# A change to a kernel

A Trainium2 kernel in raw Bass. Each change is traced through the code before it is run; then its result is given, and at the end why.

## The inputs

From the reference program:

~~~python
kernel_name = 'mk_seq_preln_d1_jaxref_r4_61c83c'
_drawn_inputs = setup_inputs
def setup_inputs(seed: int=0):
    np.random.seed(seed)
    _w = jnp.asarray
    def _L0_attn_setup():
        import jax, jax.numpy as jnp
        import numpy as np
        D_MODEL = 256
        N_HEADS = 16
        D_HEAD = D_MODEL // N_HEADS
        B, T = (2, 512)
        EPS = 1e-05
        key = jax.random.key(seed)
        ks = jax.random.split(key, 5)
        s = 1.0 / np.sqrt(D_MODEL)
        return {'x': jax.random.normal(ks[0], (B, T, D_MODEL), dtype=jnp.float32), 'W_q': jax.random.normal(ks[1], (D_MODEL, D_MODEL), dtype=jnp.float32) * s, 'W_k': jax.random.normal(ks[2], (D_MODEL, D_MODEL), dtype=jnp.float32) * s, 'W_v': jax.random.normal(ks[3], (D_MODEL, D_MODEL), dtype=jnp.float32) * s, 'W_o': jax.random.normal(ks[4], (D_MODEL, D_MODEL), dtype=jnp.float32) * s, 'gn_weight': jnp.ones((D_MODEL,), dtype=jnp.float32), 'gn_bias': jnp.zeros((D_MODEL,), dtype=jnp.float32)}
    _L0_attn_in = _L0_attn_setup()
    def _L0_ffn_setup():
        import jax, jax.numpy as jnp
        import numpy as np
        E = 8
        TOPK = 2
        PRIME = 11
        HASH_OFF = 7919
        N_SHARED = 1
        key = jax.random.key(seed)
        ks = jax.random.split(key, 8)
        B, T, C, Hs, Hr = (4, 2048, 256, 512, 256)
        sc = lambda k, shape, fan: jax.random.normal(k, shape, jnp.float32) * fan ** (-0.5)
        return {'x': jax.random.normal(ks[0], (B, T, C), jnp.float32), 't_emb': jax.random.normal(ks[1], (B, C), jnp.float32), 'sw1': sc(ks[2], (C, Hs), C), 'sb1': jnp.zeros((Hs,), jnp.float32), 'sw3': sc(ks[3], (C, Hs), C), 'sb3': jnp.zeros((Hs,), jnp.float32), 'sw2': sc(ks[4], (Hs, C), Hs), 'sb2': jnp.zeros((C,), jnp.float32), 'w1': sc(ks[5], (E, C, Hr), C), 'b1': jnp.zeros((E, Hr), jnp.float32), 'w2': sc(ks[6], (E, Hr, C), Hr), 'b2': jnp.zeros((E, C), jnp.float32)}
    _L0_ffn_in = _L0_ffn_setup()
    _d = {'L0_attn_x': _L0_attn_in['x'], 'L0_attn_W_q': _L0_attn_in['W_q'], 'L0_attn_W_k': _L0_attn_in['W_k'], 'L0_attn_W_v': _L0_attn_in['W_v'], 'L0_attn_W_o': _L0_attn_in['W_o'], 'L0_attn_gn_weight': _L0_attn_in['gn_weight'], 'L0_attn_gn_bias': _L0_attn_in['gn_bias'], 'L0_ffn_t_emb': _L0_ffn_in['t_emb'], 'L0_ffn_sw1': _L0_ffn_in['sw1'], 'L0_ffn_sb1': _L0_ffn_in['sb1'], 'L0_ffn_sw3': _L0_ffn_in['sw3'], 'L0_ffn_sb3': _L0_ffn_in['sb3'], 'L0_ffn_sw2': _L0_ffn_in['sw2'], 'L0_ffn_sb2': _L0_ffn_in['sb2'], 'L0_ffn_w1': _L0_ffn_in['w1'], 'L0_ffn_b1': _L0_ffn_in['b1'], 'L0_ffn_w2': _L0_ffn_in['w2'], 'L0_ffn_b2': _L0_ffn_in['b2']}
    _x0 = _d['L0_attn_x']
    _d['L0_attn_x'] = jax.random.normal(jax.random.fold_in(jax.random.key(seed), 1), (4, 1024, 256), dtype=_x0.dtype)
    del _x0
    return _d
def setup_inputs(seed=0):
    import zlib
    import numpy as np
    out = dict(_drawn_inputs(seed))
    spreads = {'L0_attn_gn_weight': (1.0, 0.2),
     'L0_attn_gn_bias': (0.0, 0.1),
     'L0_ffn_sb1': (0.0, 0.375),
     'L0_ffn_sb3': (0.0, 0.393),
     'L0_ffn_sb2': (0.0, 0.1),
     'L0_ffn_b1': (0.0, 0.503),
     'L0_ffn_b2': (0.0, 0.341)}
    factors = {}
    for name, (base, spread) in spreads.items():
        noise = np.random.default_rng([zlib.crc32(name.encode()), seed]).standard_normal(out[name].shape)
        drawn = base * np.exp(spread * noise) if base else spread * noise
        out[name] = jnp.asarray(drawn.astype(out[name].dtype))
    for name, factor in factors.items():
        out[name] = (out[name] * factor).astype(out[name].dtype)
    return out
~~~

## The kernel

This version passes the check below. Parts that the changes do not touch are left out, as marked.

~~~python
from contextlib import ExitStack
import concourse.bass as bass
from concourse import mybir
F32 = mybir.dt.float32
F32R = mybir.dt.float32r
ALU = mybir.AluOpType
ACT = mybir.ActivationFunctionType
P = 128
NBATCH, T, D = 4, 1024, 256
CB = D // P
NH, DH = 16, 16
EPS = 1e-5
SUPER = 256
NSUP = T // SUPER
PARTS = NBATCH * NSUP
TILES = SUPER // P
CH = 64
# ... lines 18 to 20 left out
PAIRS = 4
NE = 8
HS, HR = 512, 256
MS, MR = HS // P, HR // P
HALF = T // 2
# ... lines 26 to 31 stand in the diff
MASK_W = 3 * P + CH + 4
class SplitWeight:
    def __init__(self, nc, ctx, name, shape, lo_first=False):
        if not lo_first:
            self.hi = ctx.enter_context(nc.sbuf_tensor(name + "_hi", shape, F32R))
        with nc.sbuf_tensor(name + "_raw", shape, F32) as self.raw:
            pass
        self.lo = ctx.enter_context(nc.sbuf_tensor(name + "_lo", shape, F32R))
        if lo_first:
            self.hi = ctx.enter_context(nc.sbuf_tensor(name + "_hi", shape, F32R))
# ... lines 42 to 48 stand in the diff
        def sem(name):
            return ctx.enter_context(nc.semaphore(name))
        banks = [ctx.enter_context(nc.psum_tensor(f"bank{i}", [P, 512], F32)) for i in range(8)]
        p_bank, y_bank = banks[0:4], banks[4]
        a_bank, b_bank, c_bank = banks[5:8]
        last_out_bank = (c_bank, p_bank[2], y_bank, p_bank[3])
        h1_bank, h3_bank = (a_bank, p_bank[0]), (b_bank, p_bank[1])
        t2_bank = (b_bank, a_bank, p_bank[0], p_bank[1])
        e_bank, o_bank = (p_bank[2], p_bank[3], a_bank, b_bank), (y_bank, c_bank)
        def sb(name, shape, dt=F32, stack=ctx):
# ... lines 59 to 65 stand in the diff
        minus_half = sb("minus_half", [P, 4])
        ln_st = sb("ln_st", [P, TILES, 6])
        ln_mv = sb("ln_mv", [P, TILES, 2])
# ... lines 69 to 74 left out
        y_st = sb("y_st", [P, GROUPS, NSUP, 6])
# ... lines 76 to 78 left out
        s1b = sb("s1b", [P, MS])
        s3b = sb("s3b", [P, MS])
        r1b = sb("r1b", [P, NE, MR])
        slot_bias = sb("slot_bias", [P, NE, D])
# ... lines 83 to 89 stand in the diff
            xin = [sb_1(f"xin{i}", [P, TILES, D]) for i in range(NSUP)]
            dec = sb_1("dec", [P, 2, GROUPS, SUPER])
            wqkv_split = SplitWeight(nc, phase1, "wqkv", [P, 3, CB, D])
# ... lines 93 to 99 left out
            vexp = [sb_1(f"vexp{i}", [P, CPS, GROUPS * PAIRS, 32]) for i in range(2)]
            pm = [sb_1(f"pm{p}", [P, CPS * GROUPS, CH]) for p in range(PAIRS)]
            yhi, ylo = [None] * 2, [None] * 2
# ... lines 103 to 109 stand in the diff
            wo_hi = sb_1("wo_hi", [P, CB, D], F32R)
# ... lines 111 to 117 stand in the diff
        sil = [sb(f"sil{i}", [P, HALF]) for i in range(2)]
        gf = [sb(f"gf{i}", [P, HALF]) for i in range(3)]
        ghi0 = sb("ghi0", [P, MS, HALF], F32R)
        glo0 = sb("glo0", [P, MS, HALF], F32R)
        xr = sb("xr", [P, NE, D])
        ghi = [ghi0, sb("ghi1", [P, MS, HALF], F32R)]
        glo = [glo0, sb("glo1", [P, MS, HALF], F32R)]
        ehi = [sb(f"ehi{i}", [P, MR, 2 * P], F32R) for i in range(4)]
        elo = [sb(f"elo{i}", [P, MR, 2 * P], F32R) for i in range(4)]
        def const(name):
            return msk[:, slice(*MASK_COLS[name])]
        def slots_of_y():
            return y_bank[:].rearrange("p (g n s) -> p g s n", g=GROUPS, s=NE)
        def expert_buffer(e):
            return 3 if e == NE - 1 else e % 3
        ident, headmean, causal, parity, fade = (const(n) for n in ("ident", "headmean", "causal", "parity", "fade"))
# ... lines 134 to 140 stand in the diff
        ln_stats, ln_aggr, ln_var, ln_rstd, xn_ready = (sem(n) for n in ("ln_stats", "ln_aggr", "ln_var", "ln_rstd", "xn_ready"))
        t_done, xhi_ready, xlo_ready = sem("t_done"), sem("xhi_ready"), sem("xlo_ready")
        q_done, k_done, v_done, kt_done = (sem(n) for n in ("q_done", "k_done", "v_done", "kt_done"))
        qT_ready, kT_ready, keo_ready, v_copied, kexp_copied = (
            sem(n) for n in ("qT_ready", "kT_ready", "keo_ready", "v_copied", "kexp_copied"))
        sc_done, pm_ready, y_done, yhi_ready, ylo_ready, y_stats = (
            sem(n) for n in ("sc_done", "pm_ready", "y_done", "yhi_ready", "ylo_ready", "y_stats"))
        s_done, s_first, s_ready, s_carried = (sem(n) for n in ("s_done", "s_first", "s_ready", "s_carried"))
        gn_aggr, gn_mean, gn_dev, gn_sq, gn_e, gn_var, gn_ve, gn_rstd, gn_a, gn_ma, gn_ready = (
            sem(n) for n in ("gn_aggr", "gn_mean", "gn_dev", "gn_sq", "gn_e", "gn_var", "gn_ve", "gn_rstd", "gn_a", "gn_ma", "gn_ready"))
        wohi_ready, wolo_ready, bb_ready, ob_done, ob_copied, xres_biased, o_done, x1_ready = (
            sem(n) for n in ("wohi_ready", "wolo_ready", "bb_ready", "ob_done", "ob_copied", "xres_biased", "o_done", "x1_ready"))
        ffn_landed = [sem(f"ffn{i}_landed") for i in range(11)]
# ... lines 154 to 165 stand in the diff
        def ffn_piece(i):
            if i < 2:
                return (sw1_split, sw3_split)[i], slice(0, CB)
            if i == 6:
                return sw2_split, slice(0, MS)
            w, n = (w1_split, i - 2) if i < 6 else (w2_split, i - 7)
            return w, slice(2 * n, 2 * n + 2)
        @block.sync
        def _(sp):
            def load_x(h):
# ... lines 176 to 192 stand in the diff
                    at = slice(first, end)
                    sp.dma_start(out[b].rearrange("p (s d) -> p s d", s=NE)[:, at, :], xr[:, at, :]).then_inc(stored, 16)
            def load_xl(b, half):
                at = slice(4 * half, 4 * half + 4)
                sp.dma_start(xl[:, at, :], x1_dram[b].rearrange("p (s d) -> p s d", s=NE)[:, at, :]).then_inc(xl_landed[half], 16)
            load_x(0)
            sp.dma_start(msk[:], masks).then_inc(msk_landed, 16)
            load_x(1)
            sp.dma_start(dec[:], decay).then_inc(dec_landed, 16)
            load_x(2)
            load_x(3)
# ... lines 204 to 246 stand in the diff
                    load_xl(b + 1, half)
                store(b, (4, 8))
                sp.wait_ge(stored, (b + 1) * 32)
                sp.dma_start(xr[:], x1_dram[b + 1]).then_inc(xr_landed, 16)
            store(last, (4, 7, 8))
            sp.wait_ge(stored, last * 32 + 48)
        @block.tensor
        def _(pe):
            def split_product(o, w, x, first=True, last=True):
                n = len(w)
                for c in range(n):
# ... lines 258 to 263 stand in the diff
                if h:
                    pe.wait_ge(qT_ready, h)
                for c in range(CB):
                    for t in range(TILES):
                        mm = nc.tensor.transpose(b_bank[:, c * SUPER + t * P:c * SUPER + (t + 1) * P],
                                                 xin[h % NSUP][:, t, c * P:(c + 1) * P], ident)
                mm.then_inc(t_done, 1)
            def project_v(h):
# ... lines 272 to 275 left out
                for t in range(TILES):
                    w = [(xhi[:, c, t * P:(t + 1) * P], xlo[:, c, t * P:(t + 1) * P]) for c in range(CB)]
                    mm = split_product(a_bank[:, t * D:(t + 1) * D], w, [(wqkv_split.hi[:, 2, c, :], wqkv_split.lo[:, 2, c, :]) for c in range(CB)])
                mm.then_inc(v_done, 1)
            def project_channels(bank, i, done):
                x = [(xhi[:, c, :], xlo[:, c, :]) for c in range(CB)]
                for g in range(GROUPS):
                    w = [(wqkv_split.hi[:, i, c, g * P:(g + 1) * P], wqkv_split.lo[:, i, c, g * P:(g + 1) * P]) for c in range(CB)]
                    mm = split_product(bank[:, g * SUPER:(g + 1) * SUPER], w, x)
                mm.then_inc(done, 1)
# ... lines 286 to 296 left out
            def k_by_tokens(h):
                pe.wait_ge(kT_ready, h + 1)
                for t in range(TILES):
                    for g in range(GROUPS):
                        o = (t * GROUPS + g) * P
                        mm = nc.tensor.transpose(c_bank[:, o:o + P], kT[:, g, t * P:(t + 1) * P], ident)
                mm.then_inc(kt_done, 1)
            def scores(h):
# ... lines 305 to 315 left out
                for c in range(CPS):
                    for g in range(GROUPS):
                        o = (c * GROUPS + g) * CH
                        for p in range(PAIRS):
                            at = slice(32 * p, 32 * p + 32)
                            mm = nc.tensor.matmul(p_bank[p][:, o:o + CH], keo[at, c, g, :, :],
                                                  qT[h % 2][at, g, c * CH:(c + 1) * CH], start=True, stop=True)
                mm.then_inc(sc_done, 1)
            def state_sums(h):
                pe.wait_ge(kexp_copied, h + 1)
                pe.wait_ge(v_copied, h + 1)
                for c in range(CPS):
                    n = 2 - c % 2
                    for g in range(GROUPS):
                        o = (g * CPS + c) * 32
                        for p in range(PAIRS):
                            r = g * PAIRS + p
                            mm = nc.tensor.matmul(a_bank[32 * p:32 * p + 32, o:o + n * 32].rearrange("p (n e) -> p n e", n=n),
# ... lines 334 to 336 left out
            def from_state(h):
# ... lines 338 to 341 left out
                for c in range(first, CPS):
                    for g in range(GROUPS):
                        o = g * SUPER + c * CH
                        for p in range(PAIRS):
                            at = slice(32 * p, 32 * p + 32)
                            nc.tensor.matmul(y_bank[at, o:o + CH], state[h % 2][at, g, c, :], qT[h % 2][at, g, c * CH:(c + 1) * CH],
                                             start=(c == first and g == 0), stop=False, skip_group_check=True)
            def from_scores(h):
                pe.wait_ge(pm_ready, (h + 1) * PAIRS)
                for c in range(CPS):
                    for g in range(GROUPS):
                        o = g * SUPER + c * CH
                        for p in range(PAIRS):
                            mm = nc.tensor.matmul(y_bank[32 * p:32 * p + 32, o:o + CH], vexp[h % 2][:, c, g * PAIRS + p, :],
# ... lines 356 to 363 left out
            def output_bias(b, bank):
                pe.wait_ge(bb_ready, b + 1)
                for c in range(CB):
                    mm = nc.tensor.matmul(bank[:, 0:D], y_bb[:, c, :], wo_raw[:, c, :], start=(c == 0), stop=(c == CB - 1))
                mm.then_inc(ob_done, 1)
            def output(b, j, bank):
# ... lines 370 to 372 left out
                for i in range(2):
                    w = [(yhi[b % 2][:, c, 2 * j + i, :], ylo[b % 2][:, c, 2 * j + i, :]) for c in range(CB)]
                    mm = split_product(bank[:, i * D:(i + 1) * D], w, [(wo_hi[:, c, :], wo_lo[:, c, :]) for c in range(CB)])
                mm.then_inc(o_done, 1)
            def step(h):
                b, s = h // NSUP, h % NSUP
                if h + 1 < PARTS:
                    project_k(h + 1)
                state_sums(h)
                if b and s == 0:
                    pe.wait_ge(pm_ready, h * PAIRS + 1)
                    head_means(b - 1, p_bank[0])
                if h + 1 < PARTS:
                    project_q(h + 1)
                else:
                    transpose_x2(0, 0)
                    pe.wait_ge(pm_ready, h * PAIRS + 1)
                    output(b - 1, 2, p_bank[2])
                from_state(h)
                if h + 1 == PARTS:
                    transpose_x2(0, 1)
                    pe.wait_ge(pm_ready, h * PAIRS + 2)
                    output(b - 1, 3, p_bank[3])
                    for j in (2, 3):
                        pe.wait_ge(pm_ready, h * PAIRS + (j + 1))
                        transpose_x2(0, j)
                if b and s >= 2 and h + 1 < PARTS:
                    from_scores(h)
                if b and s == 0:
                    head_vars(b - 1, p_bank[0])
                if b and s == 1:
                    pe.wait_ge(pm_ready, h * PAIRS + 2)
                    output_bias(b - 1, p_bank[1])
                if b and s >= 2 and h + 1 < PARTS:
                    for j in range(2 * (s - 2), 2 * (s - 2) + 2):
                        pe.wait_ge(pm_ready, h * PAIRS + (j + 1))
                        output(b - 1, j, p_bank[j])
                if not (b and s >= 2) or h + 1 == PARTS:
                    from_scores(h)
                if h + 1 < PARTS:
                    k_by_tokens(h + 1)
                    project_v(h + 1)
                    if h + 2 < PARTS:
                        transpose_x(h + 2)
                    scores(h + 1)
            def transpose_x2(b, j):
                half, c = j // CB, j % CB
                if j == 0 and not (isinstance(b, int) and b == 0):
                    pe.wait_ge(gelu_ready, b * NE)
                if c == 0:
                    pe.wait_ge(xn2_ready, b * 2 + (half + 1))
                for t in range(4):
                    mm = nc.tensor.transpose(t2_bank[j][:, t * P:(t + 1) * P],
                                             xl[:, 4 * half + t, c * P:(c + 1) * P], ident)
                mm.then_inc(t2_done, 1)
            def shared(b, i):
                half, m = i // MS, i % MS
# ... lines 430 to 434 left out
                for w13, bank, done, read in ((sw1_split, h1_bank, h1_done, sil_ready), (sw3_split, h3_bank, h3_done, gf_ready)):
# ... lines 436 to 438 left out
                    split_product(bank[m % 2][:], w, x).then_inc(done, 1)
            def expert(b, q):
# ... lines 441 to 447 left out
                for m in range(MR):
                    w = [(w1_split.hi[:, e, c, m * P:(m + 1) * P], w1_split.lo[:, e, c, m * P:(m + 1) * P]) for c in range(CB)]
                    mm = split_product(e_bank[q % 4][:, m * 2 * P:(m + 1) * 2 * P], w, x)
                mm.then_inc(e_done, 1)
            def slot(b, s):
                if s in (0, 4):
                    pe.wait_ge(glo_ready, b * 8 + (s + 4))
                if s >= 2:
# ... lines 456 to 462 stand in the diff
                    pe.wait_ge(elo_ready, b * NE + (s + 2))
# ... lines 464 to 471 stand in the diff
                for q in range(3, NE):
                    expert(b, q)
                    slot(b, q - 3)
# ... lines 475 to 505 left out
            pe.wait_ge(x1_ready, last * 4)
# ... lines 507 to 521 left out
        def _(act):
# ... lines 523 to 545 left out
            def high_y(h):
                b, s = h // NSUP, h % NSUP
                act.wait_ge(y_done, h + 1)
# ... lines 549 to 551 left out
                nc.scalar.activation(yhi[b % 2][:, :, :, s * n:(s + 1) * n], slots_of_y(), ACT.Copy).then_inc(yhi_ready, 1)
            def high_wo(b):
# ... lines 554 to 558 left out
                for c in range(CB):
                    hi = nc.scalar.activation(wo_hi[:, c, :], wo_raw[:, c, :], ACT.Copy, scale=y_a[:, c:c + 1])
                hi.then_inc(wohi_ready, 1)
            def copy_bias(b, bank):
                act.wait_ge(ob_done, b + 1)
# ... lines 564 to 570 stand in the diff
                nc.scalar.activation(w.hi[:, at], w.raw[:, at], ACT.Copy).then_inc(ffn_hi, 1)
            def step(h):
                b, s = h // NSUP, h % NSUP
                if b and s == 1:
                    high_wo(b - 1)
                if h + 1 < PARTS:
                    spread_k(h + 1)
                else:
                    for j in range(4):
                        high_x2(0, j)
                if b and s == 1:
                    copy_bias(b - 1, p_bank[1])
                high_y(h)
                if h + 1 < PARTS:
                    copy_k(h + 1)
                if h + 2 < PARTS:
                    high_x(h + 2)
                if h + 1 < PARTS:
                    copy_v(h + 1)
                if h in HIGH_STEPS:
                    high_ffn(HIGH_STEPS.index(h))
            def high_x2(b, j):
                half, c = j // CB, j % CB
# ... lines 594 to 604 left out
            def high_gate(b, i):
                act.wait_ge(gf_ready, b * 8 + (i + 1))
                nc.scalar.activation(ghi[i // MS][:, i % MS, :], gf[i % 3][:], ACT.Copy).then_inc(ghi_ready, 1)
# ... lines 608 to 626 left out
            for i in (1, 0, 2):
                act.dma_start(wqkv_split.raw[:, i], wattn[:, i]).then_inc(w_landed[i], 16)
            for i in (1, 0, 2):
                act.wait_ge(w_landed[i], 16)
                nc.scalar.activation(wqkv_split.hi[:, i], wqkv_split.raw[:, i], ACT.Copy).then_inc(whi_ready, 1)
# ... lines 632 to 640 left out
            for h in range(PARTS):
                step(h)
# ... lines 643 to 646 left out
            high_wo(last)
            silu(0, 2)
            silu(0, 3)
            copy_bias(last, p_bank[3])
            high_gate(0, 2)
# ... lines 652 to 658 stand in the diff
                    silu(b + 1, i)
                    if i:
                        high_gate(b + 1, i - 1)
            experts(last, False)
        @block.vector
        def _(dve):
# ... lines 665 to 667 left out
            def ln_sums(h):
                x = xin[h % NSUP]
                dve.wait_ge(x_landed[h % NSUP], (h // NSUP + 1) * 16)
# ... lines 671 to 678 left out
                nc.vector.tensor_scalar(ln_ve[:], ln_mv[:, :, 1], EPS, None, ALU.add).then_inc(ln_var, 1)
# ... lines 680 to 689 left out
            def decay_k(h):
                dve.wait_ge(k_done, h + 1)
                nc.vector.tensor_tensor(kT[:], c_bank[:].rearrange("p (g t) -> p g t", g=GROUPS), dec[:, 1],
                                        ALU.mult).then_inc(kT_ready, 1)
            def decay_q(h):
                dve.wait_ge(q_done, h + 1)
                nc.vector.tensor_tensor(qT[h % 2][:], b_bank[:].rearrange("p (g t) -> p g t", g=GROUPS), dec[:, 0],
                                        ALU.mult).then_inc(qT_ready, 1)
            def mask_scores(h, pairs):
                dve.wait_ge(sc_done, h + 1)
                for p in pairs:
                    nc.vector.tensor_tensor(pm[p][:], p_bank[p][:].rearrange("p (a i) -> p a i", i=CH),
                                            causal.unsqueeze(1).broadcast_to([P, CPS * GROUPS, CH]), ALU.mult).then_inc(pm_ready, 1)
            def add_state(h):
                b, s = h // NSUP, h % NSUP
                now = state[h % 2]
                dve.wait_ge(s_done, h + 1)
# ... lines 707 to 709 left out
                else:
                    dve.wait_ge(s_carried, b * (NSUP - 1) + s)
                    nc.vector.tensor_tensor(now[:, :, 1:3, :], sums[:, :, 0:2, :],
                                            now[:, :, 0, :].unsqueeze(2).broadcast_to([P, GROUPS, 2, 32]), ALU.add).then_inc(s_first, 1)
                dve.wait_ge(s_first, h + 1)
                nc.vector.tensor_tensor(now[:, :, 3:5, :], sums[:, :, 2:4, :],
                                        now[:, :, 2, :].unsqueeze(2).broadcast_to([P, GROUPS, 2, 32]), ALU.add).then_inc(s_ready, 1)
            def carry_state(h):
                if h % NSUP == NSUP - 1:
# ... lines 719 to 721 left out
                for g in range(GROUPS):
                    ts = nc.vector.tensor_scalar(then[:, g, 0, :], now[:, g, CPS, :], fade[:, g:g + 1], None, ALU.mult)
                ts.then_inc(s_carried, 1)
            def low_y(h):
# ... lines 726 to 736 stand in the diff
            def gn_channels(b):
                passed(y_stats, (b + 1) * NSUP)
                for g in range(GROUPS):
                    ag = nc.vector.bn_aggr(y_mv[:, g, :], y_st[:, g, :, :].rearrange("p s k -> p (s k)"))
                ag.then_inc(gn_aggr, 1)
            def gn_spread(b, bank):
# ... lines 743 to 746 left out
                nc.vector.tensor_tensor(y_dd[:], y_d[:], y_d[:], ALU.mult).then_inc(gn_sq, 1)
                dve.wait_ge(gn_sq, b + 1)
                nc.vector.tensor_tensor(y_e[:], y_dd[:], y_mv[:, :, 1], ALU.add).then_inc(gn_e, 1)
            def gn_eps(b, bank):
                dve.wait_ge(gn_var, b + 1)
                nc.vector.tensor_scalar(y_ve[:], bank[:, 8:8 + GROUPS], EPS, None, ALU.add).then_inc(gn_ve, 1)
            def gn_affine(b):
                dve.wait_ge(gn_rstd, b + 1)
                nc.vector.tensor_tensor(y_a[:], y_r[:], gn_w[:], ALU.mult).then_inc(gn_a, 1)
                dve.wait_ge(gn_a, b + 1)
                nc.vector.tensor_tensor(y_ma[:], y_mh[:], y_a[:], ALU.mult).then_inc(gn_ma, 1)
                dve.wait_ge(gn_ma, b + 1)
                nc.vector.tensor_tensor(y_b[:], gn_b[:], y_ma[:], ALU.subtract).then_inc(gn_ready, 1)
            def low_wo(b):
# ... lines 761 to 763 left out
                for c in range(CB):
                    lo = nc.vector.scalar_tensor_tensor(wo_lo[:, c, :], wo_raw[:, c, :], y_a[:, c:c + 1], wo_hi[:, c, :].bitcast(F32),
                                                        ALU.mult, ALU.subtract)
                lo.then_inc(wolo_ready, 1)
            def residual(b, j, bank):
                dve.wait_ge(xres_biased, b * 4 + (j + 1))
                dve.wait_ge(o_done, b * 4 + (j + 1))
                part = xres[:, 2 * j:2 * j + 2, :].rearrange("p s d -> p (s d)")
                nc.vector.tensor_tensor(part, bank[:], part, ALU.add).then_inc(x1_ready, 1)
            def step(h):
                b, s = h // NSUP, h % NSUP
                if h + 1 < PARTS:
                    mask_scores(h, range(PAIRS))
                    add_state(h)
                    if b and s == 0:
                        gn_spread(b - 1, p_bank[0])
                    decay_k(h + 1)
                    decay_q(h + 1)
                    carry_state(h)
                else:
                    mask_scores(h, (2,))
                    add_state(h)
                    mask_scores(h, (3, 0, 1))
                    low_x2(0, 0)
                    low_x2(0, 1)
                    low_x2(0, 2)
                    low_x2(0, 3)
                if b and s == 1:
                    low_wo(b - 1)
                if h + 3 < PARTS:
                    ln_sums(h + 3)
                elif h + 3 == PARTS:
                    ln2_sums(0, 0)
                elif h + 2 == PARTS:
# ... lines 798 to 816 stand in the diff
                    gn_affine(b - 1)
            def ln2_sums(b, half):
                dve.wait_ge(xl_landed[half], (b + 1) * 16)
                for t in range(4):
                    bs = nc.vector.bn_stats(ln2_st[:, t, :], xl[:, 4 * half + t, :])
                bs.then_inc(ln2_stats, 1)
                passed(ln2_stats, b * 2 + (half + 1))
# ... lines 824 to 826 left out
                dve.wait_ge(ln2_aggr, b * 2 + (half + 1))
                nc.vector.tensor_scalar(ln2_ve[:], ln2_mv[:, :, 1], EPS, None, ALU.add).then_inc(ln2_var, 1)
            def ln2_apply(b, half):
                dve.wait_ge(ln2_rstd, b * 2 + (half + 1))
                for t in range(4):
                    ts = nc.vector.tensor_scalar(xl[:, 4 * half + t, :], xl[:, 4 * half + t, :], ln2_mv[:, t, 0:1], ln2_r[:, t:t + 1],
                                                 ALU.subtract, ALU.mult)
                ts.then_inc(xn2_ready, 1)
            def low_x2(b, j):
                half, c = j // CB, j % CB
                dve.wait_ge(x2hi_ready, b * 4 + (j + 1))
                at = slice(half * HALF, (half + 1) * HALF)
# ... lines 839 to 843 left out
            def gate(b, i):
# ... lines 845 to 849 left out
                nc.vector.scalar_tensor_tensor(gf[i % 3][:], h3_bank[i % 2][:], s3b[:, m:m + 1], sil[i % 2][:],
                                               ALU.add, ALU.mult).then_inc(gf_ready, 1)
            def low_gate(b, i):
                half, m = i // MS, i % MS
                dve.wait_ge(ghi_ready, b * 8 + (i + 1))
                nc.vector.tensor_tensor(glo[half][:, m, :], gf[i % 3][:], ghi[half][:, m, :].bitcast(F32),
# ... lines 856 to 858 left out
                dve.wait_ge(ehi_ready, b * NE + (q + 1))
                nc.vector.tensor_tensor(elo[k][:], hf[q % 2][:], ehi[k][:].bitcast(F32), ALU.subtract).then_inc(elo_ready, 1)
            def add_slot(b, s):
# ... lines 862 to 868 stand in the diff
                low_gate(b, 2 * MS - 1)
                for q in range(2, NE):
                    if more and q in (2, 4):
                        ln2_sums(b + 1, q // 2 - 1)
                    low_expert(b, q)
                    if more and q in (2, 4):
                        ln2_apply(b + 1, q // 2 - 1)
# ... lines 876 to 885 left out
            def low_w(i):
                lo, raw, hi = (w[:, (1, 0, 2)[i]] for w in (wqkv_split.lo, wqkv_split.raw, wqkv_split.hi))
                dve.wait_ge(whi_ready, i + 1)
                nc.vector.tensor_tensor(lo, raw, hi.bitcast(F32), ALU.subtract).then_inc(wlo_ready, 1)
# ... lines 890 to 929 left out
        def _(pool):
# ... lines 931 to 939 left out
            def spread_bias(b):
                pool.wait_ge(gn_ready, b + 1)
                if b:
# ... lines 943 to 951 stand in the diff
                w, at = ffn_piece(i)
                passed(ffn_hi, i + 1)
                nc.gpsimd.tensor_tensor(w.lo[:, at], w.raw[:, at], w.hi[:, at].bitcast(F32), ALU.subtract).then_inc(ffn_lo, 1)
            def step(h):
                b, s = h // NSUP, h % NSUP
                if b and s == 0:
                    gn_power(b - 1)
                if b and s == 1:
                    spread_bias(b - 1)
                if h + 3 < PARTS:
                    ln_power(h + 3)
                if h + 3 >= PARTS and h + 1 < PARTS:
                    ln2_power(0, h + 3 - PARTS)
                if b and s == 0:
                    pool.wait_ge(gn_ready, b)
                elif h + 3 < PARTS:
# ... lines 968 to 977 stand in the diff
                    low_ffn(LOW_STEPS.index(h))
            def ln2_power(b, half):
                pool.wait_ge(ln2_var, b * 2 + (half + 1))
                nc.gpsimd.tensor_tensor(ln2_r[:], ln2_ve[:], minus_half[:], ALU.pow).then_inc(ln2_rstd, 1)
            def experts(b, more):
                pool.wait_ge(xr_landed, (b + 1) * 16)
                nc.gpsimd.tensor_tensor(xr[:], xr[:], slot_bias[:], ALU.add).then_inc(biased, 1)
# ... lines 985 to 1003 stand in the diff
            for h in range(3):
                ln_power(h)
            for h in range(PARTS):
                step(h)
# ... lines 1008 to 1014 stand in the diff
def constants():
    import numpy as np
# ... lines 1017 to 1027 left out
    masks[:, slice(*MASK_COLS["causal"])] = np.tile(time[None, :] >= time[:, None], (2, 1))
# ... lines 1029 to 1069 left out
~~~

## The check

Each version is built for the chip and then run in the instruction-level simulator with its race detector on. The run must end, and the outputs must be finite and agree with the reference within bounds. A version can fail by a data race, a semaphore race, a deadlock, NaN or inf, wrong values, a read of memory that it has not written, or a refusal by the build. The simulator fills memory that was never written with NaN and refuses most reads of bytes that still belong to an earlier tile.

## Change 1, to the kernel above

~~~diff
--- before.py
+++ after.py
@@ -26,6 +26,7 @@
 WARM_UP = (5, 2)
 ORDER = [NE - 1] + list(range(NE - 1))
 HIGH_STEPS = (0, 1, 2, 3, 4, 6, 7, 8, 10, 11, 12)
+LOAD_STEPS = (0, 1, 2, 3, 4, 5, 6, 7, 9)
 LOW_STEPS = (2, 3, 4, 6, 7, 8, 10, 11, 12, 14, 15)
 MASK_COLS = dict(ident=(0, P), blockmask=(P, 2 * P), headmean=(2 * P, 3 * P), causal=(3 * P, 3 * P + CH),
                   parity=(3 * P + CH, 3 * P + CH + 2), fade=(3 * P + CH + 2, 3 * P + CH + 4))
@@ -42,7 +43,16 @@
     def flat(self, part, first=0, end=None):
         a = part[:, first:end]
         return a.rearrange("p a b -> p (a b)") if len(a.shape) == 3 else a.rearrange("p a b c -> p (a b c)")
+class JoinedWeight:
+    def __init__(self, nc, ctx, name, shape):
+        p, n, *rest = shape
+        with ExitStack() as at:
+            at.enter_context(nc.sbuf_tensor(name + "_before", shape, F32))
+            self.raw = at.enter_context(nc.sbuf_tensor(name + "_raw", shape, F32))
+        self.both = ctx.enter_context(nc.sbuf_tensor(name + "_both", [p, 2 * n, *rest], F32R))
+        self.hi, self.lo = self.both[:, 0:n], self.both[:, n:2 * n]
 def moe_retention(nc, xa, xs, wattn, gnw, gnb, sw1, sw3, sw2, w1, w2, sb1, sb3, b1, sb2, b2, decay, masks, out):
+    bias_dram = nc.dram_tensor("bias_scratch", [NE, D], F32).ap()
     x1_dram = nc.dram_tensor("x1_scratch", [NBATCH, P, NE * D], F32).ap()
     last = NBATCH - 1
     with ExitStack() as ctx:
@@ -59,7 +69,7 @@
             return stack.enter_context(nc.sbuf_tensor(name, shape, dt))
         sw1_split = SplitWeight(nc, ctx, "sw1", [P, CB, HS])
         sw3_split = SplitWeight(nc, ctx, "sw3", [P, CB, HS])
-        sw2_split = SplitWeight(nc, ctx, "sw2", [P, MS, D], lo_first=True)
+        sw2_split = JoinedWeight(nc, ctx, "sw2", [P, MS, D])
         msk = sb("msk", [P, MASK_W])
         gn_w = sb("gn_w", [P, GROUPS])
         gn_b = sb("gn_b", [P, GROUPS])
@@ -83,7 +93,7 @@
         xres = sb("xres", [P, NE, D])
         hf = [xres[:, MR * i:MR * (i + 1), :] for i in range(2)]
         w1_split = SplitWeight(nc, ctx, "w1", [P, NE, CB, HR], lo_first=True)
-        w2_split = SplitWeight(nc, ctx, "w2", [P, NE, MR, D], lo_first=True)
+        w2_split = JoinedWeight(nc, ctx, "w2", [P, NE, MR, D])
         with ExitStack() as phase1:
             def sb_1(name, shape, dt=F32):
                 return sb(name, shape, dt, phase1)
@@ -103,7 +113,7 @@
             for i in range(2):
                 yhi[i] = sb_1(f"yhi{i}", [P, GROUPS, NE, P], F32R)
                 if i:
-                    with nc.sbuf_tensor("slot_scratch", [P, 2, D], F32) as slot_scratch:
+                    with nc.sbuf_tensor("slot_scratch", [P, 3, D], F32) as slot_scratch:
                         pass
                 ylo[i] = sb_1(f"ylo{i}", [P, GROUPS, NE, P], F32R)
             wo_raw = sb_1("wo_raw", [P, CB, D])
@@ -111,7 +121,7 @@
             wo_lo = sb_1("wo_lo", [P, CB, D], F32R)
             y_bb = sb_1("y_bb", [P, GROUPS, P])
             o_bias = sb_1("o_bias", [P, D])
-            sbias, bias7 = slot_scratch[:, 0, :], slot_scratch[:, 1, :]
+            bias_in = slot_scratch[0:NE]
         xl = sb("xl", [P, NE, D])
         x2hi = sb("x2hi", [P, CB, T + P], F32R)
         x2lo = sb("x2lo", [P, CB, T + P], F32R)
@@ -134,7 +144,8 @@
         x_landed = [sem(f"x_landed{i}") for i in range(NSUP)]
         w_landed = [sem(f"w{n}_landed") for n in "qkvo"]
         dec_landed, msk_landed, gn_landed = sem("dec_landed"), sem("msk_landed"), sem("gn_landed")
-        xres_landed, x1_stored = sem("xres_landed"), sem("x1_stored")
+        xres_landed = [sem(f"xres{j}_landed") for j in range(4)]
+        x1_stored = [sem(f"x1{j}_stored") for j in range(4)]
         whi_ready, wlo_ready, v_cleared, kexp_cleared, half_set = (
             sem(n) for n in ("whi_ready", "wlo_ready", "v_cleared", "kexp_cleared", "half_set"))
         dve_passed, pool_passed = sem("dve_passed"), sem("pool_passed")
@@ -154,12 +165,13 @@
         ffn_scaled, ffn_hi, ffn_lo = sem("ffn_scaled"), sem("ffn_hi"), sem("ffn_lo")
         c2_landed, bias_landed, xr_landed, stored = (sem(n) for n in ("c2_landed", "bias_landed", "xr_landed", "stored"))
         xl_landed = [sem(f"xl{i}_landed") for i in range(2)]
-        bias_ready, bias_part = sem("bias_ready"), sem("bias_part")
+        bias_part, bias_stored, slots_landed = sem("bias_part"), sem("bias_stored"), sem("slots_landed")
         ln2_stats, ln2_aggr, ln2_var, ln2_rstd, xn2_ready = (
             sem(n) for n in ("ln2_stats", "ln2_aggr", "ln2_var", "ln2_rstd", "xn2_ready"))
         t2_done, x2hi_ready, x2lo_ready = sem("t2_done"), sem("x2hi_ready"), sem("x2lo_ready")
         h1_done, h3_done, sil_ready, gf_ready, ghi_ready, glo_ready = (
             sem(n) for n in ("h1_done", "h3_done", "sil_ready", "gf_ready", "ghi_ready", "glo_ready"))
+        o_half = sem("o_half")
         e_done, gelu_ready, ehi_ready, elo_ready, slot_done, biased, o_ready = (
             sem(n) for n in ("e_done", "gelu_ready", "ehi_ready", "elo_ready", "slot_done", "biased", "o_ready"))
         block = ctx.enter_context(nc.Block())
@@ -176,17 +188,24 @@
                 if h >= NSUP:
                     sp.wait_ge(t_done, h - NSUP + 1)
                 sp.dma_start(xin[h % NSUP][:], xa[h]).then_inc(x_landed[h % NSUP], 16)
-            def load_ffn(i):
+            def load_ffn(i, half):
                 w, at = ffn_piece(i)
+                n = (at.stop - at.start) // 2
+                at = slice(at.start + n * half, at.start + n * (half + 1))
                 src = (sw1, sw3, w1, w1, w1, w1, sw2, w2, w2, w2, w2)[i]
                 sp.dma_start(w.raw[:, at], src[:, at]).then_inc(ffn_landed[i], 16)
-            def store_x1(b):
-                sp.wait_ge(x1_ready, (b + 1) * 4)
-                sp.dma_start(x1_dram[b], xres[:]).then_inc(x1_stored, 16)
-            def next_xres(b):
+            def slots_of(x, j):
+                return x.rearrange("p (s d) -> p s d", s=NE)[:, 2 * j:2 * j + 2, :]
+            def store_x1(b, j):
+                sp.wait_ge(x1_ready, b * 4 + (j + 1))
+                sp.dma_start(slots_of(x1_dram[b], j), xres[:, 2 * j:2 * j + 2, :]).then_inc(x1_stored[j], 16)
+            def next_xres(b, j):
                 if b:
-                    sp.wait_ge(x1_stored, b * 16)
-                sp.dma_start(xres[:], xs[b]).then_inc(xres_landed, 16)
+                    sp.wait_ge(x1_stored[j], b * 16)
+                sp.dma_start(xres[:, 2 * j:2 * j + 2, :], slots_of(xs[b], j)).then_inc(xres_landed[j], 16)
+            def load_slot_bias(j):
+                at = slice(2 * j, 2 * j + 2)
+                sp.dma_start(slot_bias[:, at, :], bias_dram[at].partition_broadcast(P)).then_inc(slots_landed, 16)
             def store(b, ends):
                 for first, end in zip((0,) + ends, ends):
                     sp.wait_ge(o_ready, b * NE + end)
@@ -204,43 +223,67 @@
             sp.dma_start(gn_w[:], gnw).then_inc(gn_landed, 16)
             sp.dma_start(gn_b[:], gnb).then_inc(gn_landed, 16)
             load_x(4)
-            load_ffn(0)
+            load_ffn(0, 0)
+            load_ffn(0, 1)
             load_x(5)
-            load_ffn(1)
-            sp.dma_start(slot_bias[:], b2.partition_broadcast(P)).then_inc(bias_landed, 16)
-            sp.dma_start(sbias, sb2.partition_broadcast(P)).then_inc(bias_landed, 16)
-            load_x(6)
+            load_ffn(1, 0)
+            load_ffn(1, 1)
+            sp.dma_start(bias_in[:, 0, :], b2).then_inc(bias_landed, 16)
+            sp.dma_start(bias_in[1:NE, 1, :], b2[0:NE - 1]).then_inc(bias_landed, 16)
+            sp.dma_start(bias_in[0:1, 1, :], b2[NE - 1:NE]).then_inc(bias_landed, 16)
+            sp.dma_start(bias_in[:, 2, :], sb2.partition_broadcast(NE)).then_inc(bias_landed, 16)
             sp.dma_start(wo_raw[:], wattn[:, 3]).then_inc(w_landed[3], 16)
             for dst, src in ((s1b, sb1), (s3b, sb3), (r1b, b1)):
                 sp.dma_start(dst[:], src).then_inc(c2_landed, 16)
-            load_x(7)
-            load_ffn(2)
-            load_x(8)
-            load_ffn(3)
-            load_x(9)
-            load_ffn(4)
-            next_xres(0)
-            for h in range(10, 14):
-                load_x(h)
-                load_ffn(h - 5)
-            store_x1(0)
-            next_xres(1)
-            load_x(14)
-            load_ffn(9)
-            load_x(15)
-            load_ffn(10)
-            sp.wait_ge(t_done, PARTS - 2)
-            load_xl(0, 0)
-            store_x1(1)
-            next_xres(2)
-            sp.wait_ge(t_done, PARTS)
-            load_xl(0, 1)
-            store_x1(2)
-            next_xres(last)
-            sp.wait_ge(y_done, PARTS)
+            def step(h):
+                b, s = h // NSUP, h % NSUP
+                sp.wait_ge(sc_done, h + 1)
+                if b and s == 3:
+                    store_x1(b - 1, 0)
+                if b >= 2 and s == 0:
+                    store_x1(b - 2, 2)
+                if h in LOAD_STEPS:
+                    load_ffn(2 + LOAD_STEPS.index(h), 0)
+                sp.wait_ge(s_done, h + 1)
+                if b and s == 3:
+                    store_x1(b - 1, 1)
+                if b >= 2 and s == 0:
+                    store_x1(b - 2, 3)
+                if h in LOAD_STEPS:
+                    load_ffn(2 + LOAD_STEPS.index(h), 1)
+                sp.wait_ge(y_done, h + 1)
+                if b == 0:
+                    next_xres(0, s)
+                if b >= 2 and s < 2:
+                    next_xres(b - 1, 2 * s)
+                    next_xres(b - 1, 2 * s + 1)
+                if h == 3:
+                    sp.wait_ge(bias_part, 4)
+                    sp.dma_start(bias_dram, bias_in[:, 0, :]).then_inc(bias_stored, 16)
+                if h == 10:
+                    sp.wait_ge(bias_stored, 16)
+                if h in (10, 14):
+                    load_slot_bias((h - 10) // 2)
+                    load_slot_bias((h - 10) // 2 + 1)
+                if h + 3 <= PARTS:
+                    sp.wait_ge(t_done, h + 3)
+                if h + 6 < PARTS:
+                    load_x(h + 6)
+                if h == 11:
+                    load_xl(0, 0)
+                if h == 13:
+                    load_xl(0, 1)
+            for h in range(PARTS):
+                step(h)
             sp.dma_start(xr[:], x1_dram[0]).then_inc(xr_landed, 16)
-            store_x1(last)
-            sp.wait_ge(x1_stored, NBATCH * 16)
+            for j in (2, 3):
+                store_x1(last - 1, j)
+            for j in range(4):
+                next_xres(last, j)
+            for j in range(4):
+                store_x1(last, j)
+            for j in range(4):
+                sp.wait_ge(x1_stored[j], NBATCH * 16)
             with sp.Fori(0, last) as b:
                 sp.wait_ge(t2_done, (b + 1) * 4)
                 for half in range(2):
@@ -258,6 +301,13 @@
                     for j, (l, r) in enumerate(((0, 0), (1, 0), (0, 1))):
                         mm = nc.tensor.matmul(o, w[c][l], x[c][r], start=first and c == 0 and j == 0,
                                               stop=last and c == n - 1 and j == 2)
+                return mm
+            def wide_product(o, x, w):
+                n = len(w)
+                for c in range(n):
+                    hi, lo = x[c]
+                    nc.tensor.matmul(o.rearrange("p (k d) -> p k d", k=2), hi, w[c], start=c == 0, stop=c == n - 1, skip_group_check=True)
+                    mm = nc.tensor.matmul(o[:, 0:D], lo, w[c][:, 0, :], start=False, stop=c == n - 1, skip_group_check=True)
                 return mm
             def transpose_x(h):
                 pe.wait_ge(xn_ready, h + 1)
@@ -456,7 +506,7 @@
                     pe.wait_ge(o_ready, b * NE + (s - 1))
                 half, at = s // 4, slice(s % 4 * P, (s % 4 + 1) * P)
                 g = [(ghi[half][:, m, at], glo[half][:, m, at]) for m in range(MS)]
-                w = [(sw2_split.hi[:, m, :], sw2_split.lo[:, m, :]) for m in range(MS)]
+                w = [sw2_split.both[:, m::MS, :] for m in range(MS)]
                 if s == 0:
                     pe.wait_ge(elo_ready, b * NE + 2)
                 elif s < NE - 1:
@@ -464,8 +514,8 @@
                 for e, part in (((s - 1) % NE, 1), (s, 0)):
                     k = expert_buffer(e)
                     g += [(ehi[k][:, m, part * P:(part + 1) * P], elo[k][:, m, part * P:(part + 1) * P]) for m in range(MR)]
-                    w += [(w2_split.hi[:, e, m, :], w2_split.lo[:, e, m, :]) for m in range(MR)]
-                split_product(o_bank[s % 2][:, 0:D], g, w).then_inc(slot_done, 1)
+                    w += [w2_split.both[:, e::NE, m, :] for m in range(MR)]
+                wide_product(o_bank[s % 2][:], g, w).then_inc(slot_done, 1)
             def experts(b, more):
                 for q in range(3):
                     expert(b, q)
@@ -564,7 +614,7 @@
                 nc.scalar.activation(o_bias[:], bank[:, 0:D], ACT.Copy).then_inc(ob_copied, 1)
             def high_ffn(i):
                 w, at = ffn_piece(i)
-                act.wait_ge(ffn_landed[i], 16)
+                act.wait_ge(ffn_landed[i], 32)
                 if i >= 6:
                     nc.scalar.activation(w.raw[:, at], w.raw[:, at], ACT.Copy, scale=0.5 if i == 6 else 0.25).then_inc(ffn_scaled, 1)
                     act.wait_ge(ffn_scaled, i - 5)
@@ -652,7 +702,8 @@
             for i in range(4, 8):
                 silu(0, i)
                 high_gate(0, i - 1)
-            act.wait_ge(x1_stored, NBATCH * 16)
+            for j in range(4):
+                act.wait_ge(x1_stored[j], NBATCH * 16)
             with act.Fori(0, last) as b:
                 experts(b, True)
                 for i in range(2 * MS):
@@ -726,11 +777,12 @@
                 b, s = h // NSUP, h % NSUP
                 at = slice(s * (SUPER // NE), (s + 1) * (SUPER // NE))
                 if h == NSUP:
-                    dve.wait_ge(bias_ready, 1)
+                    dve.wait_ge(bias_stored, 16)
                 dve.wait_ge(yhi_ready, h + 1)
                 nc.vector.tensor_tensor(ylo[b % 2][:, :, :, at], slots_of_y(), yhi[b % 2][:, :, :, at].bitcast(F32),
                                         ALU.subtract).then_inc(ylo_ready, 1)
             def y_sums(h):
+                dve.wait_ge(yhi_ready, h + 1)
                 for g in range(GROUPS):
                     st = nc.vector.bn_stats(y_st[:, g, h % NSUP, :], y_bank[:, g * SUPER:(g + 1) * SUPER])
                 st.then_inc(y_stats, 1)
@@ -798,19 +850,24 @@
                     ln2_sums(0, 1)
                 if b and s == 0:
                     gn_eps(b - 1, p_bank[0])
+                if h + 1 == PARTS:
+                    y_sums(h)
+                    gn_channels(b)
+                    for j in (2, 3):
+                        residual(b - 1, j, p_bank[j])
+                    low_y(h)
+                    return
+                low_y(h)
+                y_sums(h)
                 if h + 3 < PARTS:
                     ln_apply(h + 3)
-                elif h + 3 == PARTS:
-                    ln2_apply(0, 0)
+                else:
+                    ln2_apply(0, h + 3 - PARTS)
                 if b and s >= 2:
                     for j in range(2 * (s - 2), 2 * (s - 2) + 2):
                         residual(b - 1, j, p_bank[j])
-                low_y(h)
-                y_sums(h)
                 if h + 2 < PARTS:
                     low_x(h + 2)
-                elif h + 2 == PARTS:
-                    ln2_apply(0, 1)
                 if s == NSUP - 1:
                     gn_channels(b)
                 if b and s == 0:
@@ -862,7 +919,9 @@
                 if s == 0:
                     dve.wait_ge(biased, b + 1)
                 dve.wait_ge(slot_done, b * NE + (s + 1))
-                nc.vector.tensor_tensor(xr[:, s, :], o_bank[s % 2][:, 0:D], xr[:, s, :], ALU.add).then_inc(o_ready, 1)
+                nc.vector.tensor_tensor(xr[:, s, :], o_bank[s % 2][:, 0:D], xr[:, s, :], ALU.add).then_inc(o_half, 1)
+                dve.wait_ge(o_half, b * NE + (s + 1))
+                nc.vector.tensor_tensor(xr[:, s, :], o_bank[s % 2][:, D:2 * D], xr[:, s, :], ALU.add).then_inc(o_ready, 1)
             def experts(b, more):
                 low_expert(b, 0)
                 low_expert(b, 1)
@@ -943,9 +1002,9 @@
                     pool.wait_ge(ob_done, b)
                 nc.gpsimd.tensor_copy(y_bb[:], y_b[:].unsqueeze(2).broadcast_to([P, GROUPS, P])).then_inc(bb_ready, 1)
             def bias_xres(b):
-                pool.wait_ge(xres_landed, (b + 1) * 16)
                 pool.wait_ge(ob_copied, b + 1)
                 for j in range(4):
+                    pool.wait_ge(xres_landed[j], (b + 1) * 16)
                     part = xres[:, 2 * j:2 * j + 2, :]
                     nc.gpsimd.tensor_tensor(part, part, o_bias[:].unsqueeze(1).broadcast_to([P, 2, D]), ALU.add).then_inc(xres_biased, 1)
             def low_ffn(i):
@@ -968,10 +1027,8 @@
                     pool.wait_ge(xn_ready, h + 4)
                 elif h + 1 < PARTS:
                     pool.wait_ge(xn2_ready, h + 4 - PARTS)
-                if h == 0:
-                    slot_bias_sums()
                 if h == 1:
-                    slot_bias_means()
+                    slot_biases()
                 if b and s == 1:
                     bias_xres(b - 1)
                 if h in LOW_STEPS:
@@ -985,19 +1042,16 @@
                 if more:
                     ln2_power(b + 1, 0)
                     ln2_power(b + 1, 1)
-            def slot_bias_sums():
-                pool.wait_ge(bias_landed, 32)
-                nc.gpsimd.tensor_scalar(sbias, sbias, 0.5, None, ALU.mult)
-                nc.gpsimd.tensor_copy(bias7, slot_bias[:, NE - 1, :]).then_inc(bias_part, 1)
-                for i, s in enumerate(reversed(range(NE))):
-                    pool.wait_ge(bias_part, i + 1)
-                    before = slot_bias[:, s - 1, :] if s else bias7
-                    nc.gpsimd.tensor_tensor(slot_bias[:, s, :], slot_bias[:, s, :], before, ALU.add).then_inc(bias_part, 1)
-            def slot_bias_means():
-                pool.wait_ge(bias_part, NE + 1)
-                nc.gpsimd.tensor_scalar(slot_bias[:], slot_bias[:], 0.25, None, ALU.mult).then_inc(bias_part, 1)
-                pool.wait_ge(bias_part, NE + 2)
-                nc.gpsimd.tensor_tensor(slot_bias[:], slot_bias[:], sbias.unsqueeze(1).broadcast_to([P, NE, D]), ALU.add).then_inc(bias_ready, 1)
+            def slot_biases():
+                pool.wait_ge(bias_landed, 64)
+                at = bias_in[:, 0, :]
+                nc.gpsimd.tensor_tensor(at, at, bias_in[:, 1, :], ALU.add).then_inc(bias_part, 1)
+                pool.wait_ge(bias_part, 1)
+                nc.gpsimd.tensor_scalar(at, at, 0.5, None, ALU.mult).then_inc(bias_part, 1)
+                pool.wait_ge(bias_part, 2)
+                nc.gpsimd.tensor_tensor(at, at, bias_in[:, 2, :], ALU.add).then_inc(bias_part, 1)
+                pool.wait_ge(bias_part, 3)
+                nc.gpsimd.tensor_scalar(at, at, 0.5, None, ALU.mult).then_inc(bias_part, 1)
             nc.gpsimd.memset(minus_half[:], -0.5).then_inc(half_set, 1)
             pool.wait_ge(half_set, 1)
             nc.gpsimd.memset(kexp[:], 0.0).then_inc(kexp_cleared, 1)
@@ -1008,7 +1062,7 @@
             gn_power(last)
             spread_bias(last)
             bias_xres(last)
-            pool.wait_ge(bias_ready, 1)
+            pool.wait_ge(slots_landed, 64)
             with pool.Fori(0, last) as b:
                 experts(b, True)
             experts(last, False)
~~~

### Trace

1. Hunks in the diff's order.
 - `LOAD_STEPS` has nine entries.
 - `JoinedWeight` adds `both`, with `raw` aliasing its second half, and `bias_dram` is new.
 - `sw2_split` and `w2_split` become joined. `slot_scratch` goes from 2 to 3 rows, and `bias_in` is its partitions 0 to 7.
 - `xres_landed` and `x1_stored` become four semaphores each. New semaphores are `bias_stored`, `slots_landed` and `o_half`; `bias_ready` goes.
 - SP: FFN loads in halves, `xres` in four parts, and loads placed per step.
 - PE: `wide_product` writes 512 columns of `o_bank`.
 - ACT: waits of 32 on `ffn_landed[i]`, and four waits on `x1_stored`.
 - DVE: `low_y` and `y_sums` move forward, with a separate order at h=15, and `add_slot` becomes two adds.
 - Pool: `slot_biases` replaces the old two-part sum.

2. Layout of `JoinedWeight`. `_before` and `_raw` are stacked and released, then `both` takes the same start. For w2, `_before` is 8·2·256·4 = 16384 bytes, so `raw` sits at +16384, exactly where `both[:, 8:16]` starts. ACT writes `hi` from `raw`. Pool's `w.lo = w.raw - w.hi` is in place element by element, after `passed(ffn_hi, i + 1)`. Hi plus lo had the same 32768 bytes before, so later addresses do not move. `slot_scratch` grows to 3072 bytes under `ylo[1]`, which has 2·8·128·4 = 8192. No space total changes.

3. Does the strided weight select the right pair? `both[:, m::MS, :]` over 8 rows gives rows m and m+4, which are hi and lo. `both[:, e::NE, m, :]` over 16 gives e and e+8. The moving operand is [128, 2, 256], 512 columns, one bank. Its first matmul has `start=c == 0` and covers all 512 columns. The next one, `o[:, 0:D]` with `start=False`, adds where the bits are already set. Columns 0:D hold hi·hi + lo·hi, and D:2D hold hi·lo, the three products of `split_product`. The Trainium skill's PSUM page says `first_mm` clears the whole bank over the quadrants written; here that is one group alone in its bank.

4. Is the upper half of `o_bank` free when written? Slot s≥2 waits `o_ready, b * NE + (s - 1)`, which counts slot s-2. `o_ready` now sits on the second add, which reads `D:2 * D`, so both reads are covered. Slot 0 waits `elo_ready, b * NE + 2`, behind DVE work that starts `experts(b)`. The end of the previous `experts` on DVE is left out, but `h1`, `h3`, `t2` and `e` banks never use `y_bank` or `c_bank`. The two adds update the same `xr[:, s, :]`, and `dve.wait_ge(o_half, b * NE + (s + 1))` orders them. Each add takes one PSUM input.

5. Slot bias values. Row s of `bias_in[:, 0]` is b2[s]; row 1 is b2[s-1] for s=1..7, and b2[7] for s=0. Four disjoint DMAs raise `bias_landed` to 64, the value waited for. ((b2[s]+b2[s-1])·0.5+sb2)·0.5 equals the old 0.25·sum + 0.5·sb2. Each Pool step waits for the prior count of `bias_part`, 1 to 3. SP waits for 4 before the store at h=3.

6. Can `low_y(4)` overwrite the scratch while it is being read? It is the first write of `ylo[1]`, and it waits `bias_stored, 16`, the full count of the DRAM store. The slot loads at h=10 (j=0,1) and h=14 (j=2,3) follow `sp.wait_ge(bias_stored, 16)`. They cover slots 0 to 7 and raise `slots_landed` to 64, which Pool awaits.

7. FFN loads. Pieces 0 and 1 are early; pieces 2..10 go at steps 0..7 and 9. A two-row piece splits 1+1, and piece 6 splits 2+2. ACT waits 32, the sum of both halves, so a mixture cannot satisfy it early. `high_ffn` for pieces 2..10 is at steps 2,3,4,6,7,8,10,11,12, each later than its load.

8. `xres` and `x1_dram`. `next_xres(0, s)` runs at h=0..3; Pool uses it at h=5. Residuals 0,1 of batch 0 come at DVE h=6, and 2,3 at h=7. SP stores them at h=7 and h=8, waiting `x1_ready` 1,2 and 3,4. Loads for batch 1 at h=8 and 9 wait `x1_stored[j]` 16. Batch 2 is the same at 11, 12, 13. After the loop, stores for batch 2 (j=2,3) wait 11 and 12. `next_xres(3, j)` waits 48, three stores. The last stores wait 13..16 and then 64. Each semaphore has one DMA in flight, because the next load follows the full chain. ACT's `hf` writes into `xres` wait for all four at 64.

9. Could SP and Pool wait on each other at h=9? Pool's `bias_xres(1)` needs parts 2 and 3, issued after `y_done` 10. PE's step 9 needs `bb_ready`, raised by `spread_bias` earlier in Pool's step 9, and DVE's `ln_apply(12)` needs `ln_power(12)`, also earlier. Neither needs `bias_xres(1)`. At h=13, `spread_bias(2)` and `ln2_power(0, 0)` again come first. No cycle.

10. `xin` and `xl`. SP step h loads x(h+6) after `t_done` h+3, exactly the slot's previous transpose. DVE's `ln_sums(h+6)` comes three steps later. `xl` occupies the four 2048-byte `xin` tiles. Half 0 is loaded at h=11 after `t_done` 14, so x12 and x13 are finished. Half 1 at h=13 is after `t_done` 16. `x1_dram[0]` was fully stored by h=9. DVE reads them at h=13 and 14. The load of `xr` still follows `y_done` 16.

11. DVE order. In ordinary steps `low_y` still precedes `y_sums`; y_done for h needs only masks, state and, at s=0 or 1, work issued earlier. At h=15 `y_sums` goes first. Does it read `y_bank` while ACT does? The skill says two engines on one bank × quadrant collide, reads included, but `dve.wait_ge(yhi_ready, h + 1)` orders it after `high_y`. `residual(2, 2)` needs `o_done` 11, issued in PE step 15 after the mask of pair 2, which DVE does first. `ln2_apply(0, 0)` and `(0, 1)` fall at h=13 and 14, before the transposes of each half. Reuse of `y_bank` by `output(last, ...)` is in lines left out; that output reads `ylo` written by `low_y(15)`.

12. Unseen points: whether `xs[b]` is two-dimensional for `slots_of`, and the exact waits of `from_state`. No printed line contradicts either. The riskiest new access is the 512-column write of `o_bank`, closed by `o_ready` moving to the second add. The next is `slot_scratch` under `ylo[1]`, closed by `bias_stored`. No fault has been found, so the forecast is a pass.

Verdict before the run: it passes the check (chance of passing: 87 in 100).

### Result

The version passed the check. It also gave the right result on a Trainium2 chip.

## Why change 1 passed

A near version failed with a data race:

~~~text
PsumBankConflict: PSUM bank conflict (core 0): Activation READ(bank4) and the earlier DVE READ(bank4) both use PSUM bank 4, partitions 0-31, and nothing orders them: the earlier instruction is DVE instruction #410 and engine Activation is only synchronized with DVE instructions through #402.
Prior Instruction I-5625 : DVE BNStats out=[dt.float32@y_st_set+42:[[48, 128], [1, 6]]] in=[dt.float32@bank4_set+256:[[512, 128], [1, 256]]]  update:S[y_stats]++1
[cut]
~~~

From that version to this one:

~~~diff
--- before.py
+++ after.py
@@ -783,5 +783,5 @@
                                         ALU.subtract).then_inc(ylo_ready, 1)
             def y_sums(h):
-                dve.wait_ge(y_done, h + 1)
+                dve.wait_ge(yhi_ready, h + 1)
                 for g in range(GROUPS):
                     st = nc.vector.bn_stats(y_st[:, g, h % NSUP, :], y_bank[:, g * SUPER:(g + 1) * SUPER])
~~~

The easiest place to break is DVE's order at `h + 1 == PARTS`. There the change runs `y_sums(h)` first, then two residuals, and `low_y(h)` last.

ACT's `high_y(h)` reads `y_bank`, and so does `bn_stats`. In every other step, and in the kernel before the change, `low_y` came first with `dve.wait_ge(yhi_ready, h + 1)`. That put the later `y_sums` behind ACT's read. With `low_y` moved last, nothing inherited that wait, so `y_sums` carries its own.

The near version waited only for `y_done, h + 1`, which says PE has finished and nothing about ACT. Its message shows DVE `BNStats` reading `bank4_set+256` and writing `y_st_set+42`. In `y_st` of shape [P, 2, 4, 6], 42 = 24 + 18, so g=1 and s=3. Only step 15 has s=3 without `low_y` first. The message is cut before it prints the ACT instruction, which is likely `high_y(15)`.

The deciding rule is on the Trainium skill's PSUM page and in the message: two engines may not access one bank and quadrant at once, reads against reads included. The near version on a chip: not run.

The trace in hindsight. The forecast was right. Step 11 decided it: it asked whether DVE reads `y_bank` while ACT does at h=15, and closed that with `dve.wait_ge(yhi_ready, h + 1)`, the very line the near version lacked.

Step 4 leaned on the unseen end of DVE's `experts`, step 11 on the unseen guard before `output(last, ...)`, and step 12 left the shape of `xs[b]` and the waits of `from_state` open. The clean run settles that `xs[b]` suits `slots_of`, and that the simulator found no conflict at the other places. The chip run adds a right result, but does not prove those orderings.

To carry over. When a change moves a PSUM reader ahead of another instruction on its engine, check whether that instruction's wait was also what separated the reader from a second engine reading the same bank. A wait on the producing matmul does not order two readers.
